# A change to a kernel

A Trainium2 kernel in raw Bass. Each change is traced through the code before it is run; then its result is given, and at the end why.

## The inputs

From the reference program:

~~~python
kernel_name = 'mk_recurrent_d1_jaxref_r4_19575c'
_drawn_inputs = setup_inputs
def setup_inputs(seed: int=0):
    np.random.seed(seed)
    _w = jnp.asarray
    def _L0_attn_setup():
        import jax, jax.numpy as jnp
        import numpy as np
        def soft_clamp(x, lo, hi, sharpness):
            c = (hi + lo) / 2.0
            r = (hi - lo) / 2.0
            xn = (x - c) / (r + 1e-08)
            return jnp.tanh(xn * sharpness) / sharpness * r + c
        key = jax.random.key(seed)
        ks = jax.random.split(key, 7)
        B, L, D, N = (2, 512, 256, 16)
        x = jax.random.normal(ks[0], (B, L, D), dtype=jnp.float32)
        Wdt = jax.random.normal(ks[1], (D, D), dtype=jnp.float32) * 0.02
        bdt = jnp.full((D,), -2.0, dtype=jnp.float32)
        WB = jax.random.normal(ks[2], (N, D), dtype=jnp.float32) * (1.0 / np.sqrt(D))
        WC = jax.random.normal(ks[3], (N, D), dtype=jnp.float32) * (1.0 / np.sqrt(D))
        A_log = jax.random.normal(ks[4], (D, N), dtype=jnp.float32) * 0.1
        Dp = jnp.full((D,), 0.1, dtype=jnp.float32)
        return {'x': x, 'Wdt': Wdt, 'bdt': bdt, 'WB': WB, 'WC': WC, 'A_log': A_log, 'Dp': Dp}
    _L0_attn_in = _L0_attn_setup()
    def _L0_ffn_setup():
        import jax, jax.numpy as jnp
        import numpy as np
        import math
        N_EXP = 8
        TOP_K = 2
        CAPACITY_FACTOR = 1.25
        def _capacity(num_tokens):
            cap = math.floor(TOP_K * CAPACITY_FACTOR * num_tokens / N_EXP)
            cap += cap % 2
            return int(cap)
        key = jax.random.key(seed)
        k1, k2, k3, k4 = jax.random.split(key, 4)
        B, C, d = (4, 256, 256)
        x = jax.random.normal(k1, (B, C, d), dtype=jnp.float32)
        w_g = jax.random.normal(k2, (d, N_EXP), dtype=jnp.float32) * 0.02
        c_fc = jax.random.normal(k3, (N_EXP, d, 4 * d), dtype=jnp.float32) * 0.02
        c_proj = jax.random.normal(k4, (N_EXP, 4 * d, d), dtype=jnp.float32) * 0.02
        return {'x': x, 'w_g': w_g, 'c_fc': c_fc, 'c_proj': c_proj}
    _L0_ffn_in = _L0_ffn_setup()
    _d = {'L0_attn_x': _L0_attn_in['x'], 'L0_attn_Wdt': _L0_attn_in['Wdt'], 'L0_attn_bdt': _L0_attn_in['bdt'], 'L0_attn_WB': _L0_attn_in['WB'], 'L0_attn_WC': _L0_attn_in['WC'], 'L0_attn_A_log': _L0_attn_in['A_log'], 'L0_attn_Dp': _L0_attn_in['Dp'], 'L0_ffn_w_g': _L0_ffn_in['w_g'], 'L0_ffn_c_fc': _L0_ffn_in['c_fc'], 'L0_ffn_c_proj': _L0_ffn_in['c_proj']}
    _x0 = _d['L0_attn_x']
    _d['L0_attn_x'] = jax.random.normal(jax.random.fold_in(jax.random.key(seed), 1), (4, 1024, 256), dtype=_x0.dtype)
    del _x0
    return _d
def setup_inputs(seed=0):
    import zlib
    import numpy as np
    out = dict(_drawn_inputs(seed))
    spreads = {'L0_attn_bdt': (-2.0, 0.6), 'L0_attn_Dp': (0.10000000149011612, 0.6)}
    factors = {'L0_attn_Wdt': 8.0, 'L0_attn_A_log': 8.0}
    for name, (base, spread) in spreads.items():
        noise = np.random.default_rng([zlib.crc32(name.encode()), seed]).standard_normal(out[name].shape)
        drawn = base * np.exp(spread * noise) if base else spread * noise
        out[name] = jnp.asarray(drawn.astype(out[name].dtype))
    for name, factor in factors.items():
        out[name] = (out[name] * factor).astype(out[name].dtype)
    return out
~~~

## The kernel

This version passes the check below. Parts that the changes do not touch are left out, as marked.

~~~python
from contextlib import ExitStack
import concourse.bass as bass
from concourse import mybir
NB, NT, D, NS = 4, 1024, 256, 16
NE, CAP, FF = 8, 1280, 1024
P = 128
DH = D // P
TOK = NB * NT
TILES = TOK // P
CH = NT // P
HALF = 64
NHALF = NT // HALF
BLK = 16
NBLK = NT // BLK
BPB = P // BLK
QUAD = 4
RING = 2 * BLK
SLOTS = NE * CAP
TS = 256
TPE = CAP // TS
PADROWS = 2 * TS
TRASH = SLOTS + PADROWS
XE_ROWS = TRASH + 2 * TOK
YPAD = 2 * BLK
FC = FF // P
CLAMP = 20.0
DT_LO, DT_HI, SHARP = 0.001, 0.1, 0.5
DT_C, DT_R = (DT_HI + DT_LO) / 2, (DT_HI - DT_LO) / 2
WIN = 2 * BLK - 1
NG = NB * DH
CONSTS = 20
def build(nc, x, wdtT, bdt, wb, wc, a_log, dpar, w_g, c_fc, c_proj, out):
    f32, bf16, i32 = mybir.dt.float32, mybir.dt.bfloat16, mybir.dt.int32
    ALU, ACT, AX = mybir.AluOpType, mybir.ActivationFunctionType, mybir.AxisListType
    ctx = ExitStack()
    with ctx:
        def sb(name, shape, dt=f32):
            return ctx.enter_context(nc.sbuf_tensor(name, shape, dt))
        def sem(name):
            return ctx.enter_context(nc.semaphore(name))
        xe = nc.dram_tensor("xe", (XE_ROWS, D), f32, kind="Internal").ap()
        ye = nc.dram_tensor("ye", (SLOTS, D), f32, kind="Internal").ap()
        feed = nc.dram_tensor("feed", (NHALF + 1, P, 2, NB * DH * HALF), f32, kind="Internal").ap()
        dx = nc.dram_tensor("dx", (NT + YPAD, NB, D), f32, kind="Internal").ap()
        ys = nc.dram_tensor("ys", (NT + YPAD, NB, D), f32, kind="Internal").ap()
# ... lines 46 to 51 left out
        pick = sb("pick", [P, BLK, P])
# ... lines 53 to 61 left out
        ARENA = 40704
        arena = sb("arena", [P, ARENA])
        at = [0]
        def take(n):
            at[0] += n
            assert at[0] <= ARENA, at[0]
            return arena[:, at[0] - n:at[0]]
        SD = NB * DH * HALF
        tanhb = take(2 * P * HALF).rearrange("p (f s t) -> p f s t", f=2, t=HALF)
        stage = take(2 * 2 * SD).rearrange("p (f w s) -> p f w s", f=2, w=2)
        da = take(RING * P).rearrange("p (t d) -> p t d", d=P)
# ... lines 73 to 75 left out
        xt = take(DH * TS).rearrange("p (k s) -> p k s", k=DH)
        hid = take(FC * TS).rearrange("p (k s) -> p k s", k=FC)
        xrow = take(2 * D).rearrange("p (c d) -> p c d", c=2)
        yrow = take(2 * D).rearrange("p (c d) -> p c d", c=2)
        wf = sb("wf", [P, DH, FF])
        wp = sb("wp", [P, FC, D])
        yx = take(2 * P).rearrange("p (w d) -> p w d", w=2)
        dxt = take(P)
        vv = take(P)
        junk = take(2 * P).rearrange("p (f d) -> p f d", f=2)
# ... lines 86 to 93 left out
        at2 = [0]
        def lay(n):
            at2[0] += n
            assert at2[0] <= ARENA, at2[0]
            return arena[:, at2[0] - n:at2[0]]
# ... lines 99 to 115 left out
        JT = TILES
# ... lines 117 to 139 left out
        def end(n):
            at3[0] += n
            assert at3[0] <= ARENA, at3[0]
            return arena[:, at3[0] - n:at3[0]]
        GR = 4
# ... lines 145 to 151 left out
        ps = [ctx.enter_context(nc.psum_tensor(f"ps{i}", [P, 512], f32)) for i in range(8)]
# ... lines 153 to 200 left out
        s_ready = sem("s_ready")
        ac_ready = sem("ac_ready")
        ta_ps = sem("ta_ps")
        exp_done = sem("exp_done")
        tu_ps = sem("tu_ps")
        u_done = sem("u_done")
        be_stage = sem("be_stage")
        tanh_done = sem("tanh_done")
        stage_in = sem("stage_in")
        cs_ready = sem("cs_ready")
        win_ready = sem("win_ready")
        y_done = sem("y_done")
        y_sb = sem("y_sb")
        x0_ps = sem("x0_ps")
        y_out = sem("y_out")
        dx_in = sem("dx_in")
        xrow_in = sem("xrow_in")
        xt_tp = sem("xt_tp")
        xt_in = sem("xt_in")
        mm1_ps = sem("mm1_ps")
        gelu_done = sem("gelu_done")
        mm2_ps = sem("mm2_ps")
        ye_sb = sem("ye_sb")
        ye_out = sem("ye_out")
        wf_in = sem("wf_in")
        wp_in = sem("wp_in")
# ... lines 227 to 238 left out
        out_tok = out.rearrange("b (i p) d -> p b i d", p=P)
        work = []
        for i in range(TPE):
            work += [("up", i, j, 4) for j in range(FC // 2)] + [("turn", i, 0, 4)] + [("down", i, c, 8) for c in range(2)]
        total = sum(w[3] for w in work)
        by_block, n = [[] for _ in range(BPB)], 0
        for w in work:
            by_block[min(BPB - 1, n * BPB // total)].append(w)
            n += w[3]
        block = ctx.enter_context(nc.Block())
        @block.sync
        def _(sp):
# ... lines 251 to 255 left out
            sp.dma_start(wg_sb, w_g.rearrange("(k p) m -> p k m", p=P)).then_inc(ld_w, 16)
            sp.dma_start(bdt_sb, bdt.rearrange("(k p) -> p k", p=P), allow_slow_non_contiguous=True).then_inc(ld_v, 16)
            sp.dma_start(alog.rearrange("p (k n) -> p k n", k=DH), a_log.rearrange("(k p) n -> p k n", p=P)).then_inc(ld_v, 16)
            sp.dma_start(dpb, dpar.rearrange("(a d) -> a d", a=1).broadcast_to([P, D])).then_inc(ld_v, 16)
# ... lines 260 to 267 left out
            for i in range(CH):
                sp.wait_ge(fst_ready, i + 1)
                for h in range(2):
                    sp.dma_start(feed[2 * i + h], fst[:, i % 2, h, :, :]).then_inc(fst_done[i % 2], 16)
            sp.dma_start(feed[NHALF], fst[:, 1, 1, :, :]).then_inc(fst_done[0], 16)
            sp.wait_ge(fst_done[0], 16 * (CH + 1))
            sp.wait_ge(fst_done[1], 16 * CH)
# ... lines 275 to 279 left out
            sp.sem_inc(ye_out, 1)
            sp.dma_start(stage[:, 0, :, :], feed[0]).then_inc(stage_in, 16)
            sp.dma_start(xrow, xe[0:TS, :].rearrange("(c p) d -> p c d", p=P)).then_inc(xrow_in, 16)
            sp.wait_ge(xt_tp, 1)
            sp.dma_start(xrow, xe[TS:2 * TS, :].rearrange("(c p) d -> p c d", p=P)).then_inc(xrow_in, 16)
            def load_dx(n, at):
                sp.wait_ge(y_done, n + 1)
                sp.dma_start(dxt, dx[at, :, :].rearrange("t b (k d) -> (t b k) d", k=DH)).then_inc(dx_in, 16)
            def store_y(n, at):
                sp.wait_ge(y_sb, n + 2)
                sp.dma_start(ys[at, :, :].rearrange("t b (k d) -> (t b k) d", k=DH), yx[:, 0, :]).then_inc(y_out, 16)
            with sp.Fori(0, CH) as m:
                sp.wait_ge(mm1_ps, m * (TPE * FC // 2) + 1)
                sp.dma_start(wf[:, :, :], c_fc[bass.ds(m, 1), :, :].rearrange("e (k p) f -> p (e k) f", p=P)).then_inc(wf_in, 16)
                sp.wait_ge(mm2_ps, m * (TPE * 2) + 1)
                sp.dma_start(wp[:, :, :], c_proj[bass.ds(m, 1), :, :].rearrange("e (k p) d -> p (e k) d", p=P)).then_inc(wp_in, 16)
                for g in range(BPB):
                    if g % 4 == 0:
                        f = g // 4
                        sp.wait_ge(tanh_done, m * 2 + f + 1)
                        sp.dma_start(stage[:, 1 - f, :, :].rearrange("p w s -> p (w s)"),
                                     feed[bass.ds(m * 2 + f + 1, 1), :, :, :].rearrange("h p w s -> p (h w s)")).then_inc(stage_in, 16)
                    load_dx(m * BPB + g, bass.ds(m * P + g * BLK, BLK))
                    for kind, i, j, _ in by_block[g]:
                        if kind == "turn":
                            sp.wait_ge(xt_tp, m * TPE + i + 2)
                            sp.dma_start(xrow, xe[bass.ds(m * CAP + (i + 2) * TS, TS), :]
                                         .rearrange("(c p) d -> p c d", p=P)).then_inc(xrow_in, 16)
                        if kind == "down" and j == 1:
                            sp.wait_ge(ye_sb, m * TPE + i + 2)
                            sp.dma_start(ye[bass.ds(m * CAP + i * TS, TS), :]
                                         .rearrange("(c p) d -> p c d", p=P), yrow).then_inc(ye_out, 16)
                    store_y(m * BPB + g, bass.ds(m * P + g * BLK, BLK))
            for n in range(NBLK, NBLK + 2):
                load_dx(n, slice(n * BLK, (n + 1) * BLK))
                store_y(n, slice(n * BLK, (n + 1) * BLK))
            sp.wait_ge(tanh_done, NHALF + 1)
            sp.wait_ge(ta_ps, NT // QUAD + 1)
            sp.wait_ge(y_out, 16 * (NBLK + 2) + 1)
            for i in range(CH):
                if i >= 2:
# ... lines 321 to 330 left out
            sp.wait_ge(padz, 16 * (NB + 1))
            sp.wait_ge(ye_out, 16 * NE * TPE + 1)
        @block.gpsimd
        def _(pool):
            g = nc.gpsimd
            n = [0]
            def made(ins):
                n[0] += 1
                ins.then_inc(consts, 1)
# ... lines 340 to 377 left out
            pool.wait_ge(route_ready, 1)
            pool.wait_ge(xn_ready, CH)
            for b in range(NB):
                for i in range(CH):
                    for k in range(2):
                        g.indirect_dma_start(
                            out=xe, out_offset=bass.IndirectOffsetOnAxis(ap=dst_i[:, k, b * CH + i:b * CH + i + 1], axis=0),
                            in_=xnat[:, b, i, :], in_offset=None,
                            bounds_check=XE_ROWS - 1, oob_is_err=True).then_inc(scat_done, 16)
            pool.wait_ge(scat_done, 16 * 2 * TILES)
            pool.sem_inc(loop_go, 1)
            pool.wait_ge(loop_go, 5)
            g.memset(win, 0.0).then_inc(init_win, 1)
            g.memset(sv, 1.0).then_inc(init_win, 1)
            pool.wait_ge(init_win, 2)
            pool.sem_inc(win_ready, 1)
            pool.sem_inc(s_ready, BLK)
            def scale_of(slot, count):
                pool.wait_ge(m_ready, count)
                g.tensor_tensor(sv[:, slot, 1:2], mx, neghalf[:, 0:1], ALU.pow).then_inc(s_ready, 1)
            def windows(half, ccols, count, blk):
                pool.wait_ge(s_ready, count)
                g.tensor_tensor(cs, ccols, sv[:, half * BLK:(half + 1) * BLK, 1], ALU.mult).then_inc(cs_ready, 1)
                pool.wait_ge(cs_ready, blk)
                pool.wait_ge(y_done, blk + 1)
                g.tensor_tensor(win[:, :, BLK - 1, :], cs.unsqueeze(2).broadcast_to([P, BLK, NG]),
                                winmask[:, :].unsqueeze(1).broadcast_to([P, BLK, NG]), ALU.mult).then_inc(win_ready, 1)
# ... lines 405 to 409 left out
            scale_of(RING - 1, NT + 1 + BLK)
            windows(1, ccol[:, NT:NT + BLK], NT + 1 + BLK, NBLK + 1)
            pool.wait_ge(ye_out, 16 * NE * TPE + 1)
            pool.wait_ge(tanh_done, NHALF + 1)
            pool.wait_ge(ta_ps, NT // QUAD + 1)
            for i in range(CH):
                if i >= 2:
                    pool.wait_ge(f_ready, NB * (i - 1))
                for b in range(NB):
                    for k, to in enumerate((g0, g1)):
                        g.indirect_dma_start(
                            out=to[:, i % 2, b, :], out_offset=None, in_=ye,
                            in_offset=bass.IndirectOffsetOnAxis(ap=src_i[:, k, b * CH + i:b * CH + i + 1], axis=0),
                            bounds_check=SLOTS - 1, oob_is_err=True).then_inc(fin_g[i % 2], 16)
        @block.vector
        def _(dve):
            v = nc.vector
            links = [0]
            def link(ins):
                links[0] += 1
                ins.then_inc(stat_chain, 1)
                dve.wait_ge(stat_chain, links[0])
            mvt = mv[:, :, :].rearrange("p (b i) s -> p b i s", b=NB)
            def statistics(i):
                dve.wait_ge(ld_x[i], 16)
                for b in range(NB):
                    last = v.bn_stats(out=stats[:, i % 2, b, :], in_=xnat[:, b, i, :])
                link(last)
                for b in range(NB):
                    last = v.bn_aggr(out=mvt[:, b, i, :], in_=stats[:, i % 2, b, :])
                link(last)
                v.tensor_scalar(vare[:, i, :], mvt[:, :, i, 1], 1e-5, None, ALU.add).then_inc(stat_ready, 1)
            def normalize(i):
                dve.wait_ge(rstd_ready, i + 1)
                for b in range(NB):
                    j = b * CH + i
                    last = v.tensor_scalar(xnat[:, b, i, :], xnat[:, b, i, :], mv[:, j, 0:1], rstd[:, j:j + 1],
                                           ALU.subtract, ALU.mult)
                last.then_inc(xn_ready, 1)
                dve.wait_ge(xn_ready, i + 1)
                if i >= 2:
                    dve.wait_ge(dx_done[i % 2], 16 * (i // 2))
                v.tensor_tensor(dxn[:, i % 2, :, :], xnat[:, :, i, :], dpb.unsqueeze(1).broadcast_to([P, NB, D]),
                                ALU.mult).then_inc(dxn_ready, 1)
# ... lines 454 to 469 left out
            def hop(ins):
                hops[0] += 1
                ins.then_inc(rt_chain, 1)
                dve.wait_ge(rt_chain, hops[0])
# ... lines 474 to 547 left out
            with dve.Fori(0, NT // RING) as r:
                for k in range(RING):
                    before = (k - 1) % RING
                    now = r * RING + (k + 1 + BLK)
                    dve.wait_ge(h_ready, now)
                    if k % QUAD == 0:
                        dve.wait_ge(exp_done, r * (RING // QUAD) + (k // QUAD + 3))
                    v.tensor_tensor(vv, hr[:, before, :], da[:, k, :], ALU.mult).then_inc(v_ready, 1)
                    dve.wait_ge(q_ready, now)
                    v.tensor_scalar(mx, qv, 1.0, None, ALU.max).then_inc(m_ready, 1)
                    dve.wait_ge(v_ready, now)
                    if k % QUAD == 0:
                        dve.wait_ge(u_done, r * (RING // QUAD) + (k // QUAD + 2))
                    v.tensor_tensor_reduce(out=junk[:, 0, :], in0=vv, in1=ur[:, k, :], scale=2.0, scalar=0.0,
                                           op0=ALU.mult, op1=ALU.add, accum_out=ac[:, 1:2])
# ... lines 563 to 569 left out
                    if k % BLK == 0:
                        dve.wait_ge(y_done, r * 2 + (k // BLK + 2))
                        dve.wait_ge(be_stage, r * 2 + (k // BLK + 1))
                    v.scalar_tensor_tensor(hr[:, k, :], vv, sv[:, before, 1:2], ur[:, k, :], ALU.mult, ALU.add)\
                        .then_inc(h_ready, 1)
# ... lines 575 to 578 left out
            dve.wait_ge(q_ready, NT + 1 + BLK)
            v.tensor_scalar(mx, qv, 1.0, None, ALU.max).then_inc(m_ready, 1)
            def last_product(i):
                f = i % 2
                dve.wait_ge(silu_done, i + 1)
                dve.wait_ge(fin_x[f], 16 * (i // 2 + 1))
                dve.wait_ge(fin_y[f], 16 * (i // 2 + 1))
                v.tensor_tensor(sl[:, f], sl[:, f], yl[:, f], ALU.mult).then_inc(f_mul, 1)
                dve.wait_ge(f_mul, i + 1)
                if i >= 2:
                    dve.wait_ge(o_out[f], 16 * (i // 2))
                v.tensor_tensor(ol[:, f], sl[:, f], xl[:, f], ALU.add).then_inc(o_ready, 1)
# ... lines 591 to 606 left out
        def _(act):
            a = nc.scalar
            links = [0]
            def link(ins):
                links[0] += 1
                ins.then_inc(act_chain, 1)
                act.wait_ge(act_chain, links[0])
# ... lines 614 to 634 left out
            act.wait_ge(gap_ready, 1)
            a.activation(pw[:, 3, :], pw[:, 0, :], ACT.Exp).then_inc(gap_exp, 1)
            for i in range(CH):
                act.wait_ge(sp_ready, i + 1)
                a.activation(spl[:, i], spl[:, i], ACT.Tanh, bias=dtbias[:, :], scale=SHARP / (DT_R + 1e-8)).then_inc(th_ready, 1)
            for i in range(CH):
                act.wait_ge(fst_ready, i + 1)
# ... lines 642 to 649 left out
            act.wait_ge(sq_ready, CH)
            act.sem_inc(loop_go, 1)
            act.wait_ge(loop_go, 5)
            act.sem_inc(exp_done, 2)
            act.sem_inc(u_done, 1)
            act.sem_inc(gelu_done, 2)
            act.sem_inc(ye_sb, 1)
            def tanh_ops(f, first, count):
                src = stage[:, f, 0, :].rearrange("p (b k t) -> p b k t", b=NB, k=DH)
                dst = tanhb[:, f, :, :].rearrange("p (b k n) t -> p b k n t", b=NB, k=DH)
                for c in range(first, first + count):
                    k, n_ = divmod(c, NS)
                    last = a.activation(dst[:, :, k, n_, :], src[:, :, k, :], ACT.Tanh, scale=a16[:, c:c + 1])
                return last
            act.wait_ge(a_ready, 1)
            act.wait_ge(stage_in, 16)
            tanh_ops(0, 0, DH * NS).then_inc(tanh_done, 1)
            act.wait_ge(x0_ps, 1)
            a.activation(yx[:, 1, :], ps[3][:, P:2 * P], ACT.Copy).then_inc(y_sb, 1)
            act.wait_ge(xt_tp, 1)
            a.activation(xt.rearrange("p k s -> p (k s)"), ps[6][:, :], ACT.Copy).then_inc(xt_in, 1)
            def y_out_of_psum(n):
                act.wait_ge(y_done, n + 2)
                act.wait_ge(y_out, n * 16 + 1)
                a.activation(yx.rearrange("p w d -> p (w d)"), ps[3][:, 0:2 * P], ACT.Copy).then_inc(y_sb, 1)
            with act.Fori(0, CH) as m:
                for g in range(BPB):
                    half = g % 2
                    act.wait_ge(q_ready, m * P + (g * BLK + 1))
                    a.activation(ring_be[:, half * BLK:(half + 1) * BLK, :], be[:, bass.ds(m * P + g * BLK, BLK), :],
                                 ACT.Copy).then_inc(be_stage, 1)
                    act.wait_ge(be_stage, m * BPB + (g + 1))
                    for q in range(BLK // QUAD):
                        t = half * BLK + q * QUAD
                        quads = m * (P // QUAD) + (g * (BLK // QUAD) + q)
                        act.wait_ge(ta_ps, quads + 2)
                        a.activation(da[:, t:t + QUAD, :].rearrange("p t d -> p (t d)"), ps[q % 2][:, :], ACT.Exp, scale=16.0)\
                            .then_inc(exp_done, 1)
                        act.wait_ge(tu_ps, quads + 1)
                        for j in range(QUAD):
                            last = a.activation(ur[:, t + j, :], ps[2][:, j * P:(j + 1) * P], ACT.Copy,
                                                scale=ring_be[:, t + j, 0:1])
                        last.then_inc(u_done, 1)
                    y_out_of_psum(m * BPB + g)
                    for kind, i, j, _ in by_block[g]:
                        if kind == "up":
                            if j == 0:
                                act.wait_ge(mm2_ps, m * (TPE * 2) + (i * 2 + 1))
                            act.wait_ge(mm1_ps, m * (TPE * FC // 2) + (i * FC // 2 + j + 2))
                            a.activation(hid[:, 2 * j:2 * j + 2, :].rearrange("p c s -> p (c s)"), ps[4 + j % 2][:, :],
                                         ACT.Gelu).then_inc(gelu_done, 1)
                        elif kind == "turn":
                            act.wait_ge(xt_tp, m * TPE + (i + 2))
                            a.activation(xt.rearrange("p k s -> p (k s)"), ps[6][:, :], ACT.Copy).then_inc(xt_in, 1)
                        elif j == 1:
                            act.wait_ge(mm2_ps, m * (TPE * 2) + (i * 2 + 3))
                            act.wait_ge(ye_out, m * (16 * TPE) + (i * 16 + 1))
                            a.activation(yrow.rearrange("p c d -> p (c d)"), ps[7][:, :], ACT.Copy).then_inc(ye_sb, 1)
                    f = g // 4
                    if g % 4 == 0:
                        act.wait_ge(stage_in, m * 32 + (16 * (f + 2)))
                        act.wait_ge(ta_ps, m * (P // QUAD) + (f * (HALF // QUAD) + 1))
                    last = tanh_ops(1 - f, 8 * (g % 4), 8)
                    if g % 4 == 3:
                        last.then_inc(tanh_done, 1)
            for n in range(NBLK, NBLK + 2):
                y_out_of_psum(n)
            for i in range(CH):
                act.wait_ge(f_ready, NB * (i + 1))
# ... lines 719 to 722 left out
        def _(pe):
# ... lines 724 to 759 left out
            t.matmul(ps[7][:, :], lows, flat, start=True, stop=True)
            t.matmul(ps[6][:, :], ones[:, :], flat, start=True, stop=True).then_inc(rank_ps, 1)
            for i in range(CH):
                pe.wait_ge(sq_ready, i + 1)
# ... lines 764 to 769 left out
                pe.wait_ge(sqb_ready, i + 1)
                t.matmul(ps[5][:, P:2 * P], bsum[:, :], sqb, start=True, stop=True).then_inc(e_ps, 1)
            pe.wait_ge(e_ps, CH)
            pe.sem_inc(loop_go, 1)
# ... lines 774 to 777 left out
            pe.sem_inc(ta_ps, 1)
            def turn_rows(n):
                for k in range(DH):
                    for c in range(2):
                        last = t.transpose(ps[6][:, k * TS + c * P:k * TS + (c + 1) * P], xrow[:, c, k * P:(k + 1) * P], ident[:, :])
                return last
            pe.wait_ge(xrow_in, 16)
            turn_rows(0).then_inc(xt_tp, 1)
            def turn_inputs(f, block_):
                c = block_ * P
                return t.transpose(ps[3][:, P:2 * P], stage[:, f, 1, c:c + P], ident[:, :])
            pe.wait_ge(stage_in, 16)
            turn_inputs(0, 0).then_inc(x0_ps, 1)
            def output(n, count):
                pe.wait_ge(win_ready, n + 1)
                pe.wait_ge(h_ready, count)
                pe.wait_ge(dx_in, (n + 1) * 16)
                pe.wait_ge(y_sb, n + 1)
            def output_products(half, following):
                if following is not None:
                    turn_inputs(*following)
                t.matmul(ps[3][:, 0:P], ident[:, :], dxt, start=True, stop=False)
                for j in range(BLK):
                    last = t.matmul(ps[3][:, 0:P], win[:, j, BLK - 1 - j:2 * BLK - 1 - j, :].rearrange("p c g -> p (c g)"), hr[:, half * BLK + j, :],
                                    start=False, stop=j == BLK - 1)
                last.then_inc(y_done, 1)
            pe.wait_ge(h_ready, BLK + 1)
            with pe.Fori(0, CH) as m:
                for g in range(BPB):
                    f = g // 4
                    if g % 4 == 0:
                        pe.wait_ge(tanh_done, m * 2 + (f + 1))
                        pe.wait_ge(stage_in, m * 32 + 16 * (f + 1))
                    for q in range(BLK // QUAD):
                        quads = m * (P // QUAD) + (g * (BLK // QUAD) + q)
                        pe.wait_ge(exp_done, quads + 1)
                        for j in range(QUAD):
                            s = (g % 4) * BLK + q * QUAD + j
                            last = t.transpose(ps[q % 2][:, j * P:(j + 1) * P], tanhb[:, f, :, s], ident[:, :])
                        last.then_inc(ta_ps, 1)
                        pe.wait_ge(u_done, quads + 1)
                        if q == 0:
                            pe.wait_ge(y_sb, m * BPB + (g + 1))
                        for j in range(QUAD):
                            last = t.matmul(ps[2][:, j * P:(j + 1) * P], pick[:, q * QUAD + j, :], yx[:, 1, :], start=True, stop=True)
                        last.then_inc(tu_ps, 1)
                    output(m * BPB + g, m * P + (g * BLK + 1))
                    if g % 4 == 3:
                        pe.wait_ge(stage_in, m * 32 + 16 * (f + 2))
                    output_products(g % 2, ((g + 1) // 4 % 2, (g + 1) % 4))
                    for kind, i, j, _ in by_block[g]:
                        if kind == "up":
                            if j == 0:
                                if i == 0:
                                    pe.wait_ge(wf_in, m * 16 + 16)
                                pe.wait_ge(xt_in, m * TPE + (i + 1))
                            pe.wait_ge(gelu_done, m * (TPE * FC // 2) + (i * FC // 2 + j + 1))
                            for c in range(2):
                                for k in range(DH):
                                    last = t.matmul(ps[4 + j % 2][:, c * TS:(c + 1) * TS],
                                                    wf[:, k, (2 * j + c) * P:(2 * j + c + 1) * P], xt[:, k, :],
                                                    start=k == 0, stop=k == DH - 1)
                            last.then_inc(mm1_ps, 1)
                        elif kind == "turn":
                            pe.wait_ge(xrow_in, m * (16 * TPE) + 16 * (i + 2))
                            turn_rows(i + 1).then_inc(xt_tp, 1)
                        else:
                            if j == 0:
                                if i == 0:
                                    pe.wait_ge(wp_in, m * 16 + 16)
                                pe.wait_ge(gelu_done, m * (TPE * FC // 2) + ((i + 1) * FC // 2 + 2))
                                pe.wait_ge(ye_sb, m * TPE + (i + 1))
                            for k in range(FC):
                                last = t.matmul(ps[7][:, j * D:(j + 1) * D], hid[:, k, j * P:(j + 1) * P], wp[:, k, :],
                                                start=k == 0, stop=k == FC - 1)
                            last.then_inc(mm2_ps, 1)
            for n in range(NBLK, NBLK + 2):
                output(n, (n - 1) * BLK + BLK + 1)
                output_products(n % 2, None)
def kernel(**inputs):
    import numpy as _np
    import concourse.bacc as _bacc
    from concourse import mybir as _mybir
    from concourse.bass_utils import run_bass_kernel_spmd as _run
    def state_columns(w):
        wt = _np.transpose(w)
        return _np.ascontiguousarray(_np.concatenate([wt] * DH, axis=1))
    laid = {
        "x": inputs["L0_attn_x"],
        "wdtT": _np.ascontiguousarray(_np.transpose(inputs["L0_attn_Wdt"])),
        "bdt": inputs["L0_attn_bdt"],
        "wb": state_columns(inputs["L0_attn_WB"]),
        "wc": state_columns(inputs["L0_attn_WC"]),
        "a_log": inputs["L0_attn_A_log"],
        "dpar": inputs["L0_attn_Dp"],
        "w_g": inputs["L0_ffn_w_g"],
        "c_fc": inputs["L0_ffn_c_fc"],
        "c_proj": inputs["L0_ffn_c_proj"],
    }
    nc = _bacc.Bacc("TRN2", target_bir_lowering=False, num_devices=1)
    arrays, args = {}, []
    for name, a in laid.items():
        a = _np.ascontiguousarray(a)
        arrays[f"in_{name}"] = a
        args.append(nc.dram_tensor(f"in_{name}", a.shape, _mybir.dt.from_np(a.dtype), kind="ExternalInput").ap())
    out = nc.dram_tensor("out_0", (NB, NT, D), _mybir.dt.float32, kind="ExternalOutput").ap()
    build(nc, *args, out)
    r = _run(nc, [arrays], core_ids=[0])
    return r.results[0]["out_0"]
~~~

## The check

Each version is built for the chip and then run in the instruction-level simulator with its race detector on. The run must end, and the outputs must be finite and agree with the reference within bounds. A version can fail by a data race, a semaphore race, a deadlock, NaN or inf, wrong values, a read of memory that it has not written, or a refusal by the build. The simulator fills memory that was never written with NaN and refuses most reads of bytes that still belong to an earlier tile. The race detector takes semaphore waits and drains, with what follows from them, as order. Queue order serves between TensorE's matmuls and transposes, except in the row-tile case below; on another engine it does not order a compute instruction's write after an earlier compute instruction's read, whatever the distance. It also counts as data races, when nothing orders them, two engines on one PSUM bank and 32-partition quadrant, reads included; two matmuls from different row tiles of one tiling mode into one bank and quadrant; and two Pool instructions in which different Q7 cores both read or both write the same 16 partitions, the cores being counted from each operand's start partition. A wait on an engine's compute instruction covers its earlier compute instructions. Most reads of SBUF or PSUM bytes last written under another tensor's name are refused, padding included.

## Change 1, to the kernel above

~~~diff
--- before.py
+++ after.py
@@ -14,6 +14,7 @@
 NBLK = NT // BLK
 BPB = P // BLK
 QUAD = 4
+QPB = BLK // QUAD
 RING = 2 * BLK
 SLOTS = NE * CAP
 TS = 256
@@ -79,7 +80,8 @@
         yrow = take(2 * D).rearrange("p (c d) -> p c d", c=2)
         wf = sb("wf", [P, DH, FF])
         wp = sb("wp", [P, FC, D])
-        yx = take(2 * P).rearrange("p (w d) -> p w d", w=2)
+        ysb = take(P)
+        xin = take(P)
         dxt = take(P)
         vv = take(P)
         junk = take(2 * P).rearrange("p (f d) -> p f d", f=2)
@@ -201,7 +203,7 @@
         s_ready = sem("s_ready")
         ac_ready = sem("ac_ready")
         ta_ps = sem("ta_ps")
-        exp_done = sem("exp_done")
+        da_done = sem("da_done")
         tu_ps = sem("tu_ps")
         u_done = sem("u_done")
         be_stage = sem("be_stage")
@@ -211,7 +213,9 @@
         win_ready = sem("win_ready")
         y_done = sem("y_done")
         y_sb = sem("y_sb")
-        x0_ps = sem("x0_ps")
+        x_ps = sem("x_ps")
+        x_sb = sem("x_sb")
+        decay_ready = sem("decay_ready")
         y_out = sem("y_out")
         dx_in = sem("dx_in")
         xrow_in = sem("xrow_in")
@@ -239,11 +243,11 @@
         out_tok = out.rearrange("b (i p) d -> p b i d", p=P)
         work = []
         for i in range(TPE):
-            work += [("up", i, j, 4) for j in range(FC // 2)] + [("turn", i, 0, 4)] + [("down", i, c, 8) for c in range(2)]
+            work += [("up", i, j, 4) for j in range(FC // 2)] + [("turn", i, 0, 1)] + [("down", i, c, 8) for c in range(2)]
         total = sum(w[3] for w in work)
-        by_block, n = [[] for _ in range(BPB)], 0
+        by_quad, n = [[] for _ in range(P // QUAD)], 0
         for w in work:
-            by_block[min(BPB - 1, n * BPB // total)].append(w)
+            by_quad[min(P // QUAD - 1, (n + w[3] // 2) * (P // QUAD) // total)].append(w)
             n += w[3]
         block = ctx.enter_context(nc.Block())
         @block.sync
@@ -286,8 +290,17 @@
                 sp.wait_ge(y_done, n + 1)
                 sp.dma_start(dxt, dx[at, :, :].rearrange("t b (k d) -> (t b k) d", k=DH)).then_inc(dx_in, 16)
             def store_y(n, at):
-                sp.wait_ge(y_sb, n + 2)
-                sp.dma_start(ys[at, :, :].rearrange("t b (k d) -> (t b k) d", k=DH), yx[:, 0, :]).then_inc(y_out, 16)
+                sp.wait_ge(y_sb, n + 1)
+                sp.dma_start(ys[at, :, :].rearrange("t b (k d) -> (t b k) d", k=DH), ysb).then_inc(y_out, 16)
+            def experts_rows(m, kind, i, j):
+                if kind == "turn":
+                    sp.wait_ge(xt_tp, m * TPE + i + 2)
+                    sp.dma_start(xrow, xe[bass.ds(m * CAP + (i + 2) * TS, TS), :]
+                                 .rearrange("(c p) d -> p c d", p=P)).then_inc(xrow_in, 16)
+                if kind == "down" and j == 1:
+                    sp.wait_ge(ye_sb, m * TPE + i + 2)
+                    sp.dma_start(ye[bass.ds(m * CAP + i * TS, TS), :]
+                                 .rearrange("(c p) d -> p c d", p=P), yrow).then_inc(ye_out, 16)
             with sp.Fori(0, CH) as m:
                 sp.wait_ge(mm1_ps, m * (TPE * FC // 2) + 1)
                 sp.dma_start(wf[:, :, :], c_fc[bass.ds(m, 1), :, :].rearrange("e (k p) f -> p (e k) f", p=P)).then_inc(wf_in, 16)
@@ -300,20 +313,15 @@
                         sp.dma_start(stage[:, 1 - f, :, :].rearrange("p w s -> p (w s)"),
                                      feed[bass.ds(m * 2 + f + 1, 1), :, :, :].rearrange("h p w s -> p (h w s)")).then_inc(stage_in, 16)
                     load_dx(m * BPB + g, bass.ds(m * P + g * BLK, BLK))
-                    for kind, i, j, _ in by_block[g]:
-                        if kind == "turn":
-                            sp.wait_ge(xt_tp, m * TPE + i + 2)
-                            sp.dma_start(xrow, xe[bass.ds(m * CAP + (i + 2) * TS, TS), :]
-                                         .rearrange("(c p) d -> p c d", p=P)).then_inc(xrow_in, 16)
-                        if kind == "down" and j == 1:
-                            sp.wait_ge(ye_sb, m * TPE + i + 2)
-                            sp.dma_start(ye[bass.ds(m * CAP + i * TS, TS), :]
-                                         .rearrange("(c p) d -> p c d", p=P), yrow).then_inc(ye_out, 16)
+                    for kind, i, j, _ in sum(by_quad[g * QPB:g * QPB + 2], []):
+                        experts_rows(m, kind, i, j)
                     store_y(m * BPB + g, bass.ds(m * P + g * BLK, BLK))
+                    for kind, i, j, _ in sum(by_quad[g * QPB + 2:(g + 1) * QPB], []):
+                        experts_rows(m, kind, i, j)
             for n in range(NBLK, NBLK + 2):
                 load_dx(n, slice(n * BLK, (n + 1) * BLK))
                 store_y(n, slice(n * BLK, (n + 1) * BLK))
-            sp.wait_ge(tanh_done, NHALF + 1)
+            sp.wait_ge(decay_ready, NHALF + 1)
             sp.wait_ge(ta_ps, NT // QUAD + 1)
             sp.wait_ge(y_out, 16 * (NBLK + 2) + 1)
             for i in range(CH):
@@ -410,7 +418,7 @@
             scale_of(RING - 1, NT + 1 + BLK)
             windows(1, ccol[:, NT:NT + BLK], NT + 1 + BLK, NBLK + 1)
             pool.wait_ge(ye_out, 16 * NE * TPE + 1)
-            pool.wait_ge(tanh_done, NHALF + 1)
+            pool.wait_ge(decay_ready, NHALF + 1)
             pool.wait_ge(ta_ps, NT // QUAD + 1)
             for i in range(CH):
                 if i >= 2:
@@ -551,7 +559,7 @@
                     now = r * RING + (k + 1 + BLK)
                     dve.wait_ge(h_ready, now)
                     if k % QUAD == 0:
-                        dve.wait_ge(exp_done, r * (RING // QUAD) + (k // QUAD + 3))
+                        dve.wait_ge(da_done, r * (RING // QUAD) + (k // QUAD + 3))
                     v.tensor_tensor(vv, hr[:, before, :], da[:, k, :], ALU.mult).then_inc(v_ready, 1)
                     dve.wait_ge(q_ready, now)
                     v.tensor_scalar(mx, qv, 1.0, None, ALU.max).then_inc(m_ready, 1)
@@ -650,7 +658,7 @@
             act.wait_ge(sq_ready, CH)
             act.sem_inc(loop_go, 1)
             act.wait_ge(loop_go, 5)
-            act.sem_inc(exp_done, 2)
+            act.sem_inc(da_done, 2)
             act.sem_inc(u_done, 1)
             act.sem_inc(gelu_done, 2)
             act.sem_inc(ye_sb, 1)
@@ -661,57 +669,71 @@
                     k, n_ = divmod(c, NS)
                     last = a.activation(dst[:, :, k, n_, :], src[:, :, k, :], ACT.Tanh, scale=a16[:, c:c + 1])
                 return last
+            def decay_ops(f):
+                for c in range(4):
+                    flat = tanhb[:, f, c * 32:(c + 1) * 32, :].rearrange("p s t -> p (s t)")
+                    last = a.activation(flat, flat, ACT.Exp, scale=16.0)
+                return last
             act.wait_ge(a_ready, 1)
             act.wait_ge(stage_in, 16)
             tanh_ops(0, 0, DH * NS).then_inc(tanh_done, 1)
-            act.wait_ge(x0_ps, 1)
-            a.activation(yx[:, 1, :], ps[3][:, P:2 * P], ACT.Copy).then_inc(y_sb, 1)
+            act.wait_ge(tanh_done, 1)
+            decay_ops(0).then_inc(decay_ready, 1)
             act.wait_ge(xt_tp, 1)
             a.activation(xt.rearrange("p k s -> p (k s)"), ps[6][:, :], ACT.Copy).then_inc(xt_in, 1)
+            def inputs_out_of_psum(n):
+                act.wait_ge(x_ps, n + 1)
+                a.activation(xin, ps[3][:, P:2 * P], ACT.Copy).then_inc(x_sb, 1)
+            inputs_out_of_psum(0)
             def y_out_of_psum(n):
                 act.wait_ge(y_done, n + 2)
                 act.wait_ge(y_out, n * 16 + 1)
-                a.activation(yx.rearrange("p w d -> p (w d)"), ps[3][:, 0:2 * P], ACT.Copy).then_inc(y_sb, 1)
+                a.activation(ysb, ps[3][:, 0:P], ACT.Copy).then_inc(y_sb, 1)
             with act.Fori(0, CH) as m:
                 for g in range(BPB):
-                    half = g % 2
+                    half, f = g % 2, g // 4
                     act.wait_ge(q_ready, m * P + (g * BLK + 1))
                     a.activation(ring_be[:, half * BLK:(half + 1) * BLK, :], be[:, bass.ds(m * P + g * BLK, BLK), :],
                                  ACT.Copy).then_inc(be_stage, 1)
-                    act.wait_ge(be_stage, m * BPB + (g + 1))
-                    for q in range(BLK // QUAD):
+                    for q in range(QPB):
                         t = half * BLK + q * QUAD
-                        quads = m * (P // QUAD) + (g * (BLK // QUAD) + q)
+                        quads = m * (P // QUAD) + (g * QPB + q)
                         act.wait_ge(ta_ps, quads + 2)
-                        a.activation(da[:, t:t + QUAD, :].rearrange("p t d -> p (t d)"), ps[q % 2][:, :], ACT.Exp, scale=16.0)\
-                            .then_inc(exp_done, 1)
+                        a.activation(da[:, t:t + QUAD, :].rearrange("p t d -> p (t d)"), ps[q % 2][:, :], ACT.Copy)\
+                            .then_inc(da_done, 1)
+                        if q == 0:
+                            act.wait_ge(be_stage, m * BPB + (g + 1))
                         act.wait_ge(tu_ps, quads + 1)
                         for j in range(QUAD):
                             last = a.activation(ur[:, t + j, :], ps[2][:, j * P:(j + 1) * P], ACT.Copy,
                                                 scale=ring_be[:, t + j, 0:1])
                         last.then_inc(u_done, 1)
-                    y_out_of_psum(m * BPB + g)
-                    for kind, i, j, _ in by_block[g]:
-                        if kind == "up":
-                            if j == 0:
-                                act.wait_ge(mm2_ps, m * (TPE * 2) + (i * 2 + 1))
-                            act.wait_ge(mm1_ps, m * (TPE * FC // 2) + (i * FC // 2 + j + 2))
-                            a.activation(hid[:, 2 * j:2 * j + 2, :].rearrange("p c s -> p (c s)"), ps[4 + j % 2][:, :],
-                                         ACT.Gelu).then_inc(gelu_done, 1)
-                        elif kind == "turn":
-                            act.wait_ge(xt_tp, m * TPE + (i + 2))
-                            a.activation(xt.rearrange("p k s -> p (k s)"), ps[6][:, :], ACT.Copy).then_inc(xt_in, 1)
-                        elif j == 1:
-                            act.wait_ge(mm2_ps, m * (TPE * 2) + (i * 2 + 3))
-                            act.wait_ge(ye_out, m * (16 * TPE) + (i * 16 + 1))
-                            a.activation(yrow.rearrange("p c d -> p (c d)"), ps[7][:, :], ACT.Copy).then_inc(ye_sb, 1)
-                    f = g // 4
-                    if g % 4 == 0:
-                        act.wait_ge(stage_in, m * 32 + (16 * (f + 2)))
-                        act.wait_ge(ta_ps, m * (P // QUAD) + (f * (HALF // QUAD) + 1))
-                    last = tanh_ops(1 - f, 8 * (g % 4), 8)
+                        if q == 1:
+                            y_out_of_psum(m * BPB + g)
+                        for kind, i, j, _ in by_quad[g * QPB + q]:
+                            if kind == "up":
+                                if j == 0:
+                                    act.wait_ge(mm2_ps, m * (TPE * 2) + (i * 2 + 1))
+                                act.wait_ge(mm1_ps, m * (TPE * FC // 2) + (i * FC // 2 + j + 2))
+                                a.activation(hid[:, 2 * j:2 * j + 2, :].rearrange("p c s -> p (c s)"), ps[4 + j % 2][:, :],
+                                             ACT.Gelu).then_inc(gelu_done, 1)
+                            elif kind == "turn":
+                                act.wait_ge(xt_tp, m * TPE + (i + 2))
+                                a.activation(xt.rearrange("p k s -> p (k s)"), ps[6][:, :], ACT.Copy).then_inc(xt_in, 1)
+                            elif j == 1:
+                                act.wait_ge(mm2_ps, m * (TPE * 2) + (i * 2 + 3))
+                                act.wait_ge(ye_out, m * (16 * TPE) + (i * 16 + 1))
+                                a.activation(yrow.rearrange("p c d -> p (c d)"), ps[7][:, :], ACT.Copy).then_inc(ye_sb, 1)
+                        if q == QPB - 1:
+                            inputs_out_of_psum(m * BPB + (g + 1))
+                        if g % 4 == 0 and q == 0:
+                            act.wait_ge(stage_in, m * 32 + (16 * (f + 2)))
+                            act.wait_ge(ta_ps, m * (P // QUAD) + (f * (HALF // QUAD) + 1))
+                        last = tanh_ops(1 - f, 2 * (QPB * (g % 4) + q), 2)
                     if g % 4 == 3:
                         last.then_inc(tanh_done, 1)
+                        act.wait_ge(tanh_done, m * 2 + (f + 2))
+                        decay_ops(1 - f).then_inc(decay_ready, 1)
             for n in range(NBLK, NBLK + 2):
                 y_out_of_psum(n)
             for i in range(CH):
@@ -787,15 +809,11 @@
                 c = block_ * P
                 return t.transpose(ps[3][:, P:2 * P], stage[:, f, 1, c:c + P], ident[:, :])
             pe.wait_ge(stage_in, 16)
-            turn_inputs(0, 0).then_inc(x0_ps, 1)
-            def output(n, count):
+            turn_inputs(0, 0).then_inc(x_ps, 1)
+            def output(n, count, half):
                 pe.wait_ge(win_ready, n + 1)
                 pe.wait_ge(h_ready, count)
                 pe.wait_ge(dx_in, (n + 1) * 16)
-                pe.wait_ge(y_sb, n + 1)
-            def output_products(half, following):
-                if following is not None:
-                    turn_inputs(*following)
                 t.matmul(ps[3][:, 0:P], ident[:, :], dxt, start=True, stop=False)
                 for j in range(BLK):
                     last = t.matmul(ps[3][:, 0:P], win[:, j, BLK - 1 - j:2 * BLK - 1 - j, :].rearrange("p c g -> p (c g)"), hr[:, half * BLK + j, :],
@@ -806,54 +824,56 @@
                 for g in range(BPB):
                     f = g // 4
                     if g % 4 == 0:
-                        pe.wait_ge(tanh_done, m * 2 + (f + 1))
-                        pe.wait_ge(stage_in, m * 32 + 16 * (f + 1))
-                    for q in range(BLK // QUAD):
-                        quads = m * (P // QUAD) + (g * (BLK // QUAD) + q)
-                        pe.wait_ge(exp_done, quads + 1)
+                        pe.wait_ge(decay_ready, m * 2 + (f + 1))
+                    pe.wait_ge(x_sb, m * BPB + (g + 1))
+                    for q in range(QPB):
+                        quads = m * (P // QUAD) + (g * QPB + q)
+                        pe.wait_ge(da_done, quads + 1)
                         for j in range(QUAD):
                             s = (g % 4) * BLK + q * QUAD + j
                             last = t.transpose(ps[q % 2][:, j * P:(j + 1) * P], tanhb[:, f, :, s], ident[:, :])
                         last.then_inc(ta_ps, 1)
                         pe.wait_ge(u_done, quads + 1)
-                        if q == 0:
-                            pe.wait_ge(y_sb, m * BPB + (g + 1))
                         for j in range(QUAD):
-                            last = t.matmul(ps[2][:, j * P:(j + 1) * P], pick[:, q * QUAD + j, :], yx[:, 1, :], start=True, stop=True)
+                            last = t.matmul(ps[2][:, j * P:(j + 1) * P], pick[:, q * QUAD + j, :], xin, start=True, stop=True)
                         last.then_inc(tu_ps, 1)
-                    output(m * BPB + g, m * P + (g * BLK + 1))
+                        if q == 1:
+                            output(m * BPB + g, m * P + (g * BLK + 1), g % 2)
+                        for kind, i, j, _ in by_quad[g * QPB + q]:
+                            if kind == "up":
+                                if j == 0:
+                                    if i == 0:
+                                        pe.wait_ge(wf_in, m * 16 + 16)
+                                    pe.wait_ge(xt_in, m * TPE + (i + 1))
+                                pe.wait_ge(gelu_done, m * (TPE * FC // 2) + (i * FC // 2 + j + 1))
+                                for c in range(2):
+                                    for k in range(DH):
+                                        last = t.matmul(ps[4 + j % 2][:, c * TS:(c + 1) * TS],
+                                                        wf[:, k, (2 * j + c) * P:(2 * j + c + 1) * P], xt[:, k, :],
+                                                        start=k == 0, stop=k == DH - 1)
+                                last.then_inc(mm1_ps, 1)
+                            elif kind == "turn":
+                                pe.wait_ge(xrow_in, m * (16 * TPE) + 16 * (i + 2))
+                                turn_rows(i + 1).then_inc(xt_tp, 1)
+                            else:
+                                if j == 0:
+                                    if i == 0:
+                                        pe.wait_ge(wp_in, m * 16 + 16)
+                                    pe.wait_ge(gelu_done, m * (TPE * FC // 2) + ((i + 1) * FC // 2 + 2))
+                                    pe.wait_ge(ye_sb, m * TPE + (i + 1))
+                                for k in range(FC):
+                                    last = t.matmul(ps[7][:, j * D:(j + 1) * D], hid[:, k, j * P:(j + 1) * P], wp[:, k, :],
+                                                    start=k == 0, stop=k == FC - 1)
+                                last.then_inc(mm2_ps, 1)
+                    pe.wait_ge(y_sb, m * BPB + (g + 1))
                     if g % 4 == 3:
                         pe.wait_ge(stage_in, m * 32 + 16 * (f + 2))
-                    output_products(g % 2, ((g + 1) // 4 % 2, (g + 1) % 4))
-                    for kind, i, j, _ in by_block[g]:
-                        if kind == "up":
-                            if j == 0:
-                                if i == 0:
-                                    pe.wait_ge(wf_in, m * 16 + 16)
-                                pe.wait_ge(xt_in, m * TPE + (i + 1))
-                            pe.wait_ge(gelu_done, m * (TPE * FC // 2) + (i * FC // 2 + j + 1))
-                            for c in range(2):
-                                for k in range(DH):
-                                    last = t.matmul(ps[4 + j % 2][:, c * TS:(c + 1) * TS],
-                                                    wf[:, k, (2 * j + c) * P:(2 * j + c + 1) * P], xt[:, k, :],
-                                                    start=k == 0, stop=k == DH - 1)
-                            last.then_inc(mm1_ps, 1)
-                        elif kind == "turn":
-                            pe.wait_ge(xrow_in, m * (16 * TPE) + 16 * (i + 2))
-                            turn_rows(i + 1).then_inc(xt_tp, 1)
-                        else:
-                            if j == 0:
-                                if i == 0:
-                                    pe.wait_ge(wp_in, m * 16 + 16)
-                                pe.wait_ge(gelu_done, m * (TPE * FC // 2) + ((i + 1) * FC // 2 + 2))
-                                pe.wait_ge(ye_sb, m * TPE + (i + 1))
-                            for k in range(FC):
-                                last = t.matmul(ps[7][:, j * D:(j + 1) * D], hid[:, k, j * P:(j + 1) * P], wp[:, k, :],
-                                                start=k == 0, stop=k == FC - 1)
-                            last.then_inc(mm2_ps, 1)
+                    turn_inputs((g + 1) // 4 % 2, (g + 1) % 4).then_inc(x_ps, 1)
+            pe.wait_ge(x_sb, NBLK + 1)
             for n in range(NBLK, NBLK + 2):
-                output(n, (n - 1) * BLK + BLK + 1)
-                output_products(n % 2, None)
+                if n > NBLK:
+                    pe.wait_ge(y_sb, n)
+                output(n, (n - 1) * BLK + BLK + 1, n % 2)
 def kernel(**inputs):
     import numpy as _np
     import concourse.bacc as _bacc
~~~

### Trace

1. Hunks in order.
 - `QPB = 4` is new.
 - `yx` (2P) splits into `ysb` and `xin` (P each), so the arena sum does not change.
 - `exp_done` becomes `da_done`. `x0_ps` becomes `x_ps`, and `x_sb` and `decay_ready` are new.
 - `by_block` becomes `by_quad`, with 32 lists.
 - SP: `store_y` waits one lower and sits between the rows of quads 0-1 and those of quads 2-3. The tail waits on `decay_ready`.
 - Pool: the tail waits on `decay_ready`. DVE: `da_done`.
 - ACT: Exp runs in place on `tanhb`, `da` is a Copy, ps[3] is drained in two copies, expert work runs per quad, and tanh goes two columns per quad.
 - PE: output moves to q==1, the input transpose moves to block end, and expert work runs per quad.

2. Can `by_quad` lose or reorder work? Each i weighs 16+1+16 = 33, so total = 165. The first item gives 2*32//165 = 0. The last has n = 157, giving 161*32//165 = 31. The key n + w//2 never falls, because the next key adds w - w//2 plus a nonnegative term. All items stay in order and inside one trip of m.

3. ps[3], right half. Block n starts with `pe.wait_ge(x_sb, m * BPB + (g + 1))`, which is n+1. The prologue turn gives x_ps = 1, ACT copies, and x_sb = 1 serves n = 0. At the end of block n PE increments x_ps to n+2, and ACT's `inputs_out_of_psum(n+1)` waits for n+2 and makes x_sb n+2, which block n+1 needs. For n = 63, x_sb reaches 65, matching `pe.wait_ge(x_sb, NBLK + 1)`. The `xin` overwrite follows x_ps, and that covers all earlier pick matmuls on PE, so the write after read is ordered.

4. ps[3], left half, and bank conflicts. `y_sb` no longer gets the x0 copy, so after output n it is n+1. PE waits for n+1 before `turn_inputs`, so the transpose never meets ACT's read of y. Output n at q==1 follows the x_sb wait, so it never meets ACT's read of x. In the epilogue, n = 64 has y_sb ≥ 64 already from the last block, and n = 65 waits `y_sb, n` = 65, which output 64's copy supplies. `turn_inputs` is outside the accumulation group, so the bank's written bits are not cleared mid-sum, the concern that the Trainium skill's PSUM page raises.

5. Is `ysb` safe? `store_y` waits for y_sb n+1, the copy of output n. The next copy waits for y_out 16n+1, the same expression as before, so the store of n-1 has landed. The `+1` seed for y_out, like the seed for y_done, is in left-out lines, and the diff does not change it.

6. Does output at q==1 come too early? The PE wait is h_ready ≥ 16n+1. DVE waits for t+17 before step t, so 16n+1 means that steps below 16(n-1) are finished. Output n therefore reads ring half n%2, holding block n-2, complete. The overwrite of that half in block n waits for y_done n+2, which is output n. win_ready n+1 needs window n. By the last call, (NBLK+1, NT+1+BLK), that needs the scale from DVE step 16(n-1). DVE reaches its mx there with da_done = 4(n-1)+3, supplied by the first quad of block n-1. Nothing from block n is required, so no cycle appears. Lines 405 to 409 are not printed; the tail call fixes the pattern.

7. `da` writes. The be_stage wait moved behind the Copy. The Copy reads only ps[q%2] and writes `da`; its guard against DVE's reads two blocks back is `q_ready` ≥ 16n+1, still ahead of it. The `ur` activations read `ring_be` after the moved wait. PE's `da_done, quads + 1` with seed 2 means that quad quads-2 was copied out, which is the same bank. DVE's +3 matches seed 2.

8. In-place Exp. `tanh_ops` writes all 32 columns: first = 2*(4*(g%4)+q) runs 0, 2, ..., 30. The last one increments tanh_done to 2m+f+2, ACT waits for exactly that, then `decay_ops(1 - f)` runs. Four slices of 32 cover 128 states, each 2048 elements in and out at identical addresses. decay_ready starts at 1 and becomes 2m+f+2. PE waits for 2m+f+1 at g%4 == 0, which is the half it is about to transpose. It ends at 17 = NHALF+1, as SP and Pool expect. exp then transpose equals transpose then exp, with scale 16 applied once, and `da` uses plain Copy.

9. Does tanh overwrite `tanhb[1-f]` while PE reads it? At g%4 == 0, q == 0 ACT waits for ta_ps ≥ 32m+16f+1, which is every transpose of the previous half. Those followed decay_ready, so ACT's own earlier Exp is ordered as well. Closed.

10. `stage` reuse. The DMA into stage[1-f] waits for tanh_done 2m+f+1. PE's last transpose from that half comes at g%4 == 2. ACT waited on its x_ps before the tanh that incremented tanh_done, so PE's read is ordered before the DMA. The removed PE wait on stage_in at g%4 == 0 is replaced by the one at g%4 == 3 before the first transpose from the new half; the first half has `pe.wait_ge(stage_in, 16)`.

11. Expert chains. Up waits for gelu_done idx+1 with seed 2, so the gelu two back on the same bank is done. ACT's up waits for mm1_ps idx+2 from the same quad's PE work, and PE issues that before anything needing this gelu. The ps[6] rewrite at turn i follows xt_in i+1, and ps[7] waits for ye_sb. The `xt` overwrite waits for the turn, which is after the ups. Banks 4 to 7 stay ordered.

12. Deadlock across SP. Block n: stage DMA, dx load (y_done n+1, output n-1), rows for quads 0-1, store y, rows for quads 2-3. ye_sb in quad 1 needs ACT past `y_out_of_psum(n)`, which needs store n-1, issued a block earlier, and output n, whose dx load precedes the rows. ACT at q==3 waits for x_ps; PE's turn needs y_sb from ACT's q==1 and, at g%4 == 3, a stage DMA issued three blocks before. At a new m, SP needs mm1_ps 20m+1 and mm2_ps 10m+1, finished by PE in quad 31. No cycle.

13. Tail overlays. decay_ready 17 comes later than tanh_done 17 and follows ACT's x_ps wait, so it covers PE's last read of `stage` and `xin`. Exact overlay offsets are left out, but the cover is no weaker than the replaced wait. Other uses of the renamed names in left-out lines cannot be seen.

14. Weighing: every moved access has a counted wait. The riskiest is ps[3], shared by PE's transpose and ACT's y copy, closed by `pe.wait_ge(y_sb, m * BPB + (g + 1))` and by the x_sb wait at block start. Next is the in-place Exp, closed by the tanh_done wait. The forecast is a pass, with residual doubt in the left-out Pool loop and overlays.

Verdict before the run: it passes the check (chance of passing: 86 in 100).

### Result

The version passed the check.

## Why change 1 passed

A near version failed with a data race:

~~~text
RaceCondition: Single-core race (core 0)
WRITE(arena) without proper synchronization with prior op WRITE(arena) which is Activation instruction #2464, but this WRITE is only synchronized with Activation instructions through #2461. The current op is SDMA packets on SWDGE queue 0 (qPoolDynamic) engines 0,1,2,3,4,5,6,7,8,9,10,11,12,13,14,15 (#64 on engine 0).
Prior Instruction I-3183 : ACT Activation out=[dt.float32@arena_set+4096:[[40704, 128], [1, 2048]]] in=[dt.float32@arena_set+4096:[[40704, 128], [1, 2048]], 0, 16, 0] func=ActivationFunctionType.Exp 
[cut]
~~~

From that version to this one:

~~~diff
--- before.py
+++ after.py
@@ -322,5 +322,5 @@
                 load_dx(n, slice(n * BLK, (n + 1) * BLK))
                 store_y(n, slice(n * BLK, (n + 1) * BLK))
-            sp.wait_ge(tanh_done, NHALF + 1)
+            sp.wait_ge(decay_ready, NHALF + 1)
             sp.wait_ge(ta_ps, NT // QUAD + 1)
             sp.wait_ge(y_out, 16 * (NBLK + 2) + 1)
@@ -419,5 +419,5 @@
             windows(1, ccol[:, NT:NT + BLK], NT + 1 + BLK, NBLK + 1)
             pool.wait_ge(ye_out, 16 * NE * TPE + 1)
-            pool.wait_ge(tanh_done, NHALF + 1)
+            pool.wait_ge(decay_ready, NHALF + 1)
             pool.wait_ge(ta_ps, NT // QUAD + 1)
             for i in range(CH):
~~~

The change adds ACT writes after the last tanh: `decay_ops(1 - f)` runs Exp in place on `tanhb`, which lies in `arena`. The tail then overlays that memory with gathers issued from Pool. The line that keeps this right is `pool.wait_ge(decay_ready, NHALF + 1)`: `decay_ready` starts with 1 from the prologue and gains 16 in the loop, so 17 is met only after the last of the four final Exp slices.

The near version waited for `tanh_done` at 17, which the last tanh meets. Its message says the gather was synchronized with ACT only through #2461, while the earlier write is #2464, func Exp, 2048 elements at +4096. In elements that is slice c = 2 of half 0, the half that the last trip decays (f = 1). If #2461 is the last tanh (likely), c = 2 is indeed #2464. The message names the pair; the exact overlay of `g0` and `g1` is not printed.

Before the change Exp wrote `da` from PSUM, so the last tanh was ACT's last write to `tanhb` and `tanh_done` sufficed. SP's tail got the same replacement; a race there alone is not run. The deciding rule, that a wait on an engine's compute instruction covers it and its earlier compute instructions, comes from the check's description; that it does not cover later ones is confirmed by the message.

On a chip. No chip run of this version is shown, and a pass in the simulator leaves that open.

The trace in hindsight. The forecast was right. Step 13 decided the point that the near run tests, with step 8 supplying the count of 17. Step 13 argued from PE's reads of `stage` and `xin` and called the new wait "no weaker"; it never said that the Exp writes themselves make the old wait insufficient, and step 14 ranked ps[3] as the riskiest place. Recounted and in agreement: total 165, last key 31, `x_sb` 65, `first` up to 30. Steps 5, 6 and 13 leaned on left-out lines (the `y_out` seed, the Pool loop, the overlay offsets); the pass settles these doubts for the simulator only.

To carry over. When a change adds a later write to a buffer behind an existing completion signal, find every wait on the old signal that guards reuse of that memory, tail overlays included, and check that it now counts the new last writer.
